# A change to a kernel

A Trainium2 kernel in raw Bass. Each change is traced through the code before it is run; then its result is given, and at the end why.

## The inputs

From the reference program:

~~~python
kernel_name = 'mk_pixart_seq_d2_seqx_r4_7b0447'
~~~

The reference program's inputs, by name, type and shape:

~~~text
x: float32 [8, 112, 256]
ctx_1024: float32 [8, 375, 256]
cond_1024: float32 [8, 256]
L0_xcond_Wq: float32 [256, 256]
L0_xcond_bq: float32 [256]
L0_xcond_Wkv: float32 [256, 512]
L0_xcond_bkv: float32 [512]
L0_xcond_Wp: float32 [256, 256]
L0_xcond_bp: float32 [256]
L0_xcond_Wss_q: float32 [256, 512]
L0_xcond_bss_q: float32 [512]
L0_xcond_Wss_kv: float32 [256, 512]
L0_xcond_bss_kv: float32 [512]
L1_xcond_ada_w: float32 [256, 1536]
L1_xcond_ada_b: float32 [1536]
L1_xcond_qkv_w: float32 [256, 768]
L1_xcond_qkv_b: float32 [768]
L1_xcond_self_o_w: float32 [256, 256]
L1_xcond_self_o_b: float32 [256]
L1_xcond_norm2_g: float32 [256]
L1_xcond_norm2_b: float32 [256]
L1_xcond_q_w: float32 [256, 256]
L1_xcond_q_b: float32 [256]
L1_xcond_kv_w: float32 [256, 512]
L1_xcond_kv_b: float32 [512]
L1_xcond_cross_o_w: float32 [256, 256]
L1_xcond_cross_o_b: float32 [256]
L1_xcond_mlp_w1: float32 [256, 1024]
L1_xcond_mlp_b1: float32 [1024]
L1_xcond_mlp_w2: float32 [1024, 256]
L1_xcond_mlp_b2: float32 [256]
~~~

## The kernel

This version passes the check below. Parts that the changes do not touch are left out, as marked.

~~~python
from contextlib import ExitStack
import numpy as np
import concourse.bass as bass
from concourse import mybir
F32 = mybir.dt.float32
BF16 = mybir.dt.bfloat16
ALU = mybir.AluOpType
ACT = mybir.ActivationFunctionType
AX_X = mybir.AxisListType.X
P = 128
B, T, L, C = 8, 112, 375, 256
H, D = 16, 16
CH = C // P
HC = P // D
HID = 4 * C
NH = HID // P
NT = 3
KT = L // NT
GH = 4
NG = H // GH
SCALE = float(D) ** -0.5
TERMS_K = [0, 1, 0, 1, 2, 0]
TERMS_Q = [0, 0, 1, 1, 0, 2]
NTERM = 6
DEEP = NTERM * D
AUG = DEEP + 3
QP = H * 2 * T + P - T
KW = H * L + 4
KRING = 3
NPROB = 6
NMAX = 6
BF_ONES = float(np.frombuffer(np.uint32(0x3F803F80).tobytes(), np.float32)[0])
SEQ = ([(0, b) for b in range(6)] + [(1, 0), (1, 1), (0, 6), (1, 2), (1, 3), (0, 7)]
       + [(1, 4), (1, 5), (2, 0), (2, 1), (2, 2), (1, 6), (1, 7)] + [(2, b) for b in range(3, 8)])
NA = len(SEQ)
POS = {a: i for i, a in enumerate(SEQ)}
def layer(i):
    return SEQ[i][0]
def batch(i):
    return SEQ[i][1]
def cross(i):
    return layer(i) != 1
def steps(i):
    return 12 if cross(i) else 4
def place(h):
    return h % HC * CH + h // HC
UNIT0 = [sum(steps(j) for j in range(i)) for i in range(NA + 1)]
CROSS = [i for i in range(NA) if cross(i)]
NC = len(CROSS)
CIDX = {i: n for n, i in enumerate(CROSS)}
SELF_NO = {i: n for n, i in enumerate(j for j in range(NA) if not cross(j))}
PRE = 16
START = [PRE + n for n in UNIT0]
END = START[NA]
STEP_OF = {START[i] + u: (i, u) for i in range(NA) for u in range(steps(i))}
def cross_start(ci):
    return START[CROSS[ci]] if ci >= 0 else {-1: 4, -2: 1, -3: 0}[ci]
LOAD = [0.0] * (END + 40)
TASKS = {}
def put(g, *task, cost=0.0):
    TASKS.setdefault(g, []).append(task)
    LOAD[g] += cost
    return g
def lightest(lo, hi, cost, *task):
    g = min(range(lo, hi + 1), key=lambda g: (LOAD[g] + 0.02 * (g - lo), g))
    return put(g, *task, cost=cost)
for i in range(NA):
    for u in range(steps(i)):
        LOAD[START[i] + u] += 0.2
MAX_AT, CHAIN_AT, N_AT, VALUES_AT, TAIL_AT, K_LAND = {}, {}, {}, {}, {}, {}
for i in range(NA):
    end = START[i + 1]
    if cross(i):
        VALUES_AT[i] = [[START[i] + 4, START[i] + 7, START[i] + 10, end + 1][u // 3] for u in range(12)]
    else:
        VALUES_AT[i] = [[START[i] + 3, end + 1][u // 2] for u in range(4)]
    for g in sorted(set(VALUES_AT[i])):
        LOAD[g] += 0.7 if cross(i) else 0.5
    nxt = steps(i + 1) if i + 1 < NA else 12
    TAIL_AT[i] = [end + 3, end + 5, end + (8 if nxt == 12 else 6)]
    if i == POS[1, 7]:
        TAIL_AT[i][2] = end + 6
    for g, cost in zip(TAIL_AT[i], (0.4, 0.2, 0.8)):
        LOAD[g] += cost
def after(g, us):
    while us > 0 and g < END:
        us -= max(LOAD[g] + 0.35, 0.6 if g >= 12 else 1.4)
        g += 1
    return g
def ahead(g, us):
    while us > 0 and g > PRE:
        g -= 1
        us -= max(LOAD[g] + 0.35, 0.6)
    return g
T_AT, K_AT, V_AT, STATS_AT, XNC_AT = {}, {}, {}, {}, {}
T_AT[0], K_AT[0], V_AT[0] = [1, 1], [2, 2], [3, 3, 6]
T_AT[1], K_AT[1] = [4, 4], [5, 5]
T_AT[2], K_AT[2] = [10, 11], [13, START[0] + 1]
COST = {"T": 0.24, "K": 1.05, "V": 0.8}
for kind, at in (("T", T_AT), ("K", K_AT), ("V", V_AT)):
    for ci, where in list(at.items()):
        for n, g in enumerate(where):
            put(g, kind, ci, n, cost=COST[kind])
for ci in range(3, NC):
    g = cross_start(ci - 2)
    T_AT[ci] = [put(g - 6, "T", ci, 0, cost=0.24), put(g - 5, "T", ci, 1, cost=0.24)]
for ci in range(3, NC):
    g = cross_start(ci - 2)
    k0 = put(max(g - 3, after(T_AT[ci][1], 2.2)), "K", ci, 0, cost=1.05)
    K_AT[ci] = [k0, put(max(g - 1, k0 + 2), "K", ci, 1, cost=1.05)]
for ci in range(1, NC):
    g = cross_start(ci - 1)
    V_AT[ci] = [put(g + 2 + n + n // 2, "V", ci, n, cost=0.8) for n in range(3)]
for ci in range(B):
    STATS_AT[ci] = [T_AT[ci][0] - 6 + t for t in range(3)] if ci > 2 else [5, 5, 5] if ci == 2 else [0, 0, 0]
    XNC_AT[ci] = 7 if ci == 2 else T_AT[ci][0] - 3 if ci > 2 else 0
NORM_AT, X_AT, Q_AT, KS_AT, VS_AT = {}, {}, {}, {}, {}
for b, (n, x) in enumerate([(0, 0), (0, 0), (2, 8), (3, 9)]):
    NORM_AT[0, b], X_AT[0, b] = n, put(x, "X", (0, b), 0, cost=0.2)
Q_AT[0, 0] = put(0, "Q", (0, 0), 0, cost=1.4)
Q_AT[0, 2] = put(12, "Q", (0, 2), 0, cost=1.4)
for b in range(4, 8):
    g = START[(b - 4) // 2] + 3 * (b % 2) - 2
    NORM_AT[0, b] = g
    x = max(g + 5, after(g + 3, 3.0))
    X_AT[0, b] = lightest(x, x + 1, 0.2, "X", (0, b), 0)
    if b % 2:
        x = max(X_AT[0, b] + 2, after(X_AT[0, b], 2.0))
        Q_AT[0, b - 1] = lightest(x, x + 3, 1.4, "Q", (0, b - 1), 0)
for lay in (1, 2, 3):
    for b in sorted(range(B), key=lambda b: POS[lay - 1, b]):
        i = POS[lay - 1, b]
        g = NORM_AT[lay, b] = TAIL_AT[i][2] + 1
        if lay < 3 and b % 2 == 0:
            g = NORM_AT[lay, b] = max(g, TAIL_AT[POS[lay - 1, b + 1]][2] - 2)
        if lay == 3 and b >= 6:
            X_AT[lay, b] = END
            put(END, "X", (lay, b), 0)
            NORM_AT[lay, b] = min(g, END) if b == 6 else END
            continue
        x = max(g + 5, after(g + 3, 3.0))
        X_AT[lay, b] = lightest(x, x + 1, 0.2, "X", (lay, b), 0)
        if lay < 3 and b % 2:
            x = max(X_AT[lay, b], X_AT[lay, b - 1])
            x = max(x + 2, after(x, 2.0))
            q = Q_AT[lay, b - 1] = lightest(x, x + 1, 1.4, "Q", (lay, b - 1), 0)
            if lay == 1:
                ks = max(q + 2, after(q, 3.8))
                ks = KS_AT[lay, b - 1] = lightest(ks, ks + 1, 1.4, "KS", (lay, b - 1), 0)
                for bb in (b - 1, b):
                    VS_AT[lay, bb] = lightest(x, ks + 2, 0.75, "VS", (lay, bb), 0)
B_AT = [START[0] + 7, START[2] + 3, START[4] + 8]
for n, g in enumerate(B_AT):
    put(g, "B", n, 0, cost=0.8)
A_AT = []
for n, (lo, hi) in enumerate([(5, 7), (8, 9), (10, 11), (12, 14)]):
    A_AT.append(lightest(START[0] + lo, START[0] + hi, 1.3, "A", n, 0))
A_AT.append(lightest(START[1] + 4, START[1] + 10, 1.3, "A", 4, 0))
for i in range(NA):
    if i == 0:
        CHAIN_AT[i], N_AT[i] = 12, 13
    else:
        N_AT[i] = min(START[i] - 4, ahead(START[i], 3.8 if cross(i - 1) else 5.6))
        CHAIN_AT[i] = min(N_AT[i] - 1, ahead(N_AT[i], 1.9 if i != NA - 2 else 0.0))
    put(N_AT[i], "N", i, 0, cost=0.1)
FILL_RANK = {k: n for n, k in enumerate(("N", "K", "X", "Q", "KS", "VS", "V", "T", "B", "A"))}
FILLS = {g: sorted(t, key=lambda f: FILL_RANK[f[0]]) for g, t in TASKS.items()}
FILL_NO = {}
for g in sorted(FILLS):
    for f in FILLS[g]:
        FILL_NO[f] = len(FILL_NO)
def invert(table, many=False):
    found = {}
    for key, where in sorted(table.items(), key=lambda kw: kw[1] if not many else kw[1][0]):
        for n, g in enumerate(where if many else [where]):
            found.setdefault(g, []).append((key, n) if many else key)
    return found
VALUES, TAILS, STATS = (invert(t, True) for t in (VALUES_AT, TAIL_AT, STATS_AT))
CHAINS, XNCS = invert(CHAIN_AT), invert(XNC_AT)
NORM_ORDER = sorted(NORM_AT, key=lambda p: (NORM_AT[p], FILL_NO["X", p, 0]))
NORM_NO = {p: n for n, p in enumerate(NORM_ORDER)}
NORMS = {}
for p in NORM_ORDER:
    NORMS.setdefault(NORM_AT[p], []).append(p)
PAIRS = sorted(Q_AT, key=lambda p: min(X_AT[p], X_AT[p[0], p[1] + 1]))
PAIR_NO = {p: n for n, p in enumerate(PAIRS)}
LAST_OF = {}
for p in PAIRS:
    readers = [("Q", p, 0)] + ([("KS", p, 0), ("VS", p, 0), ("VS", (1, p[1] + 1), 0)] if p[0] == 1 else [])
    LAST_OF[p] = max(readers, key=lambda f: FILL_NO[f])
JOBS = sorted((f for f in FILL_NO if f[0] in ("Q", "KS")), key=lambda f: FILL_NO[f])
JOB_NO = {f: n for n, f in enumerate(JOBS)}
SP_AT, SP_LOAD, SP_WANTS, ISSUED = {}, [0] * (END + 40), [], {}
def put_sp(g, *what, n=2):
    SP_AT.setdefault(g, []).append(what)
    SP_LOAD[g] += n
def spread_sp(g, *what):
    for part in range(3):
        while g >= PRE and (SP_LOAD[g] >= 2 or what[0] == "K" and (g in N_AT.values() or g + 1 in N_AT.values())
                            or what[1][0] == "KS" and any(h in N_AT.values() for h in range(g, g + 3))):
            g += 1
        put_sp(g, *what, part)
    ISSUED[what] = after(g, 3.8 if what[1][0] == "KS" else 3.0)
for i in range(NA):
    put_sp(N_AT[i], "N", i, 0, n=1)
for part in range(3):
    put_sp(6, "K", (1,), part)
SP_WANTS += [(max(K_AT[ci][1] + 2, after(K_AT[ci][1], 3.2)), (ci,)) for ci in range(2, NC)]
for f in JOBS[1:]:
    g = {"Q": Q_AT, "KS": KS_AT}[f[0]][f[1]]
    SP_WANTS.append((max(g + 2, after(g, 5.0)), f))
for g, key in sorted(SP_WANTS, key=lambda w: (w[0], len(w[1]))):
    spread_sp(g, "K" if len(key) == 1 else "J", key)
for g in SP_AT:
    SP_AT[g].sort(key=lambda w: w[0] != "N")
BUSY = [0.0] * (END + 40)
for i in range(NA):
    for g, cost in ((CHAIN_AT[i], 0.9), (N_AT[i], 0.2), (TAIL_AT[i][0], 0.7), (TAIL_AT[i][2], 0.45)):
        BUSY[g] += cost
for p, g in NORM_AT.items():
    BUSY[g] += 0.6
    BUSY[g + 2] += 0.35
for ci in range(NC):
    for g in K_AT[ci]:
        BUSY[g] += 0.6
    if 2 <= ci < B:
        for g in STATS_AT[ci]:
            BUSY[g] += 0.45
        BUSY[XNC_AT[ci]] += 1.0
for i in range(NA):
    last = CHAIN_AT[i] - 1
    if i == 0:
        MAX_AT[i] = [6 + k // 3 for k in range(12)] + [10, 10, 11, 11]
        for g in MAX_AT[i]:
            LOAD[g] += 0.18
            BUSY[g] += 0.55
        continue
    lay, b = SEQ[i]
    ready = max(ISSUED.get(("J", (kind, (lay, b - b % 2), 0)), 4) for kind in ("Q", "KS"))
    ci = CIDX.get(i)
    first = max(ISSUED.get(("K", (ci,)), 14), ready, last - 18) if cross(i) else max(ready, last - 10)
    if i >= NMAX:
        first = max(first, CHAIN_AT[i - NMAX] + 1)
    count = H if cross(i) else 4
    cost, pe = (0.55, 0.16) if cross(i) else (0.65, 0.25)
    chosen = []
    for k in range(count):
        g = min(range(first, last + 1), key=lambda g: (max(LOAD[g] + pe, BUSY[g] + cost) - max(LOAD[g], BUSY[g])
                                                       + 0.3 * max(0, chosen.count(g) - 1) + 0.2 * (g == last) + 0.005 * (g - first)))
        chosen.append(g)
        LOAD[g] += pe
        BUSY[g] += cost
    MAX_AT[i] = sorted(chosen)
MAXES, MAX_NO = invert(MAX_AT, True), {}
for g in sorted(MAXES):
    for m in MAXES[g]:
        MAX_NO[m] = len(MAX_NO)
RING = 4
BANK, COUNT = {}, {}
def take(use, bank):
    BANK[use], COUNT[use] = bank, sum(b == bank for b in BANK.values()) + 1
for g in range(END):
    for use in FILLS.get(g, []) + MAXES.get(g, []):
        take(use, len(BANK) % RING)
for n, use in enumerate([("X", (3, 6), 0), ("X", (3, 7), 0)]):
    if use not in BANK:
        take(use, n)
USES = [sum(b == bank for b in BANK.values()) for bank in range(RING)]
MODS = [1.0, 0.0, 1.0, 0.0, 0.0, 1.0, 0.0, 1.0]
Q_SCALE, Q_BIAS, KV_SCALE, KV_BIAS, MSA_SHIFT, MSA_SCALE, MLP_SHIFT, MLP_SCALE = range(8)
ADA_PART = [0, C, 3 * C, 4 * C]
ADA_GATE = [2 * C, 5 * C]
QKB0_LOADS, SMALL_LOADS = 4, 10
BUSY_BEHIND = {("X", (0, 1), 0): 12, ("Q", (0, 0), 0): 8, ("T", 0, 1): 16, ("K", 0, 1): 8, ("V", 0, 1): 8, ("T", 1, 1): 12, ("K", 1, 0): 8,
               ("N", 0, 0): 4, ("K", 2, 0): 8}
def wait(eng, sem, count):
    if count > 0:
        eng.wait_ge(sem, count)
class Shared:
    pass
class Semaphores:
    def __init__(self, nc):
        self.nc, self.all = nc, []
    def new(self, name):
        self.all.append(self.nc.alloc_semaphore(name))
        return self.all[-1]
    def __enter__(self):
        return self
    def __exit__(self, *_):
        self.nc.clear_and_free_semaphores(self.all)
        self.nc.all_engine_barrier()
def chunks(w):
    return w.rearrange("(k p) n -> p k n", p=P)
def allocate(nc, ctx):
    sh = Shared()
    def sb(name, shape, dt=F32):
        return ctx.enter_context(nc.sbuf_tensor(name, shape, dt))
    bank = [ctx.enter_context(nc.psum_tensor(f"bank{i}", [P, 512], F32)) for i in range(8)]
    sh.score, sh.score_t, sh.pv, sh.cx, sh.tb = bank[0:2], bank[2:4], bank[4], bank[5:7], bank[7]
    sh.ident, sh.ident_bf = sb("ident", [P, P]), sb("ident_bf", [P, P], BF16)
    sh.x = sb("x_tokens", [T, B, C])
    sh.ctx = [sb(f"ctx_tokens{r}", [KT, NT, C]) for r in range(2)]
    sh.ctx_stats, sh.ctx_mv, sh.ctx_rstd = (sb("ctx_stats", [KT, 2, NT, 6]), sb("ctx_mv", [KT, 2, NT, 2]), sb("ctx_rstd", [KT, 2, NT]))
    sh.ct = [sb(f"ctx_t{i}", [P, CH, L]) for i in range(2)]
    sh.wq = [sb("wq0", [P, CH, C]), sb("wqkv1", [P, CH, 3 * C])]
    sh.wq.append(sh.wq[0])
    sh.wkv = [sb("wkv0", [P, CH, 2 * C]), None, sb("wkv2", [P, CH, 2 * C])]
    sh.wo = [sb(f"wo{i}", [P, CH, C]) for i in range(3)]
    z = sb("late_space", [P, CH * 2 * HID + CH * B * T])
    sh.wss = z[:, 0:CH * 4 * C].rearrange("p (g k n) -> p g k n", g=2, k=CH)
# ... lines 311 to 354 left out
    sh.rden, sh.on, sh.ot = sb("rden", [T, H]), sb("on", [T, C]), sb("ot", [P, CH, T])
# ... lines 356 to 358 left out
def signals(sems):
    sg = Shared()
    sg.cond_in = sems.new("cond_in")
    sg.cond_psum = sems.new("cond_psum")
    sg.bmod_in = sems.new("bmod_in")
    sg.qkb0_in = sems.new("qkb0_in")
    sg.k_first_in = sems.new("k_first_in")
    sg.job_second_in = sems.new("job_second_in")
    sg.small_in = sems.new("small_in")
    sg.x_in0 = sems.new("x_in0")
    sg.x_in1 = sems.new("x_in1")
    sg.wss_kv_in = sems.new("wss_kv_in")
    sg.wss_q_in = sems.new("wss_q_in")
    sg.wada_in = sems.new("wada_in")
    sg.wlate_in = sems.new("wlate_in")
    sg.ada_in = sems.new("ada_in")
    sg.mlp_in = sems.new("mlp_in")
    sg.brow_in = sems.new("brow_in")
    sg.gate_dram = sems.new("gate_dram")
    sg.gate_m_in = sems.new("gate_m_in")
    sg.zeroed = sems.new("zeroed")
    sg.ident_set = sems.new("ident_set")
    sg.pads_set = sems.new("pads_set")
    sg.ones_set = sems.new("ones_set")
    sg.kself_set = sems.new("kself_set")
    sg.pv_zero = sems.new("pv_zero")
    sg.exp0 = sems.new("exp0")
    sg.silu_step = sems.new("silu_step")
    sg.silu_psum = sems.new("silu_psum")
    sg.silu_t_done = sems.new("silu_t_done")
    sg.mod_kv_psum = sems.new("mod_kv_psum")
    sg.mod_q_psum = sems.new("mod_q_psum")
    sg.mod_kv = sems.new("mod_kv")
    sg.mod_q = sems.new("mod_q")
    sg.mod_ada = sems.new("mod_ada")
    sg.bvw_done = sems.new("bvw_done")
    sg.bo_done = sems.new("bo_done")
    sg.gates_done = sems.new("gates_done")
    sg.fill_psum = sems.new("fill_psum")
    sg.st_psum = sems.new("st_psum")
    sg.s_psum = sems.new("s_psum")
    sg.pv_psum = sems.new("pv_psum")
    sg.tail1 = sems.new("tail1")
    sg.tail2 = sems.new("tail2")
    sg.tail3 = sems.new("tail3")
    sg.exp_done = sems.new("exp_done")
    sg.pv_read = sems.new("pv_read")
    sg.kp0_done = sems.new("kp0_done")
    sg.mid_done = sems.new("mid_done")
    sg.nm_step = sems.new("nm_step")
    sg.rden_done = sems.new("rden_done")
    sg.on_done = sems.new("on_done")
    sg.ot_done = sems.new("ot_done")
    sg.x_done = sems.new("x_done")
    sg.gated_done = sems.new("gated_done")
    sg.base_done = sems.new("base_done")
    sg.bog_done = sems.new("bog_done")
    sg.xn_stats = sems.new("xn_stats")
    sg.xn_aggr = sems.new("xn_aggr")
    sg.xn_veps, sg.cst_veps, sg.half_set, sg.base_m_done = (sems.new(n) for n in ("xn_veps", "cst_veps", "half_set", "base_m_done"))
    sg.xn_rstd = sems.new("xn_rstd")
    sg.xn_done = sems.new("xn_done")
    sg.cst_stats = sems.new("cst_stats")
    sg.cst_aggr = sems.new("cst_aggr")
    sg.cst_rstd = sems.new("cst_rstd")
    sg.xnc_done = sems.new("xnc_done")
    sg.job_step = sems.new("job_step")
    sg.h_psum = sems.new("h_psum")
    sg.y_psum = sems.new("y_psum")
    sg.hid_done = sems.new("hid_done")
    sg.y_step = sems.new("y_step")
    sg.stored = sems.new("stored")
    sg.ring_free = [sems.new(f"ring_free{i}") for i in range(RING)]
    sg.ctx_in = [sems.new(f"ctx_in{i}") for i in range(2)]
    sg.gate_in = [sems.new(f"gate_in{i}") for i in range(4)]
    sg.split = [sems.new(f"split{m}") for m in range(CH)]
    sg.k_in = [sems.new(f"k_in{i}") for i in range(KRING)]
    sg.job_in = [sems.new(f"job_in{i}") for i in range(2)]
    sg.nm_in = [sems.new(f"nm_in{i}") for i in range(2)]
    sg.stage_in = [sems.new(f"stage_in{i}") for i in range(6)]
    sg.q0_ordered, sg.k0_ordered, sg.late_ordered = sems.new("q0_ordered"), sems.new("k0_ordered"), sems.new("late_ordered")
    sg.wv_in = [sems.new(f"wv_in{i}") for i in range(3)]
    sg.wo_in = [sems.new(f"wo_in{i}") for i in range(3)]
    return sg
def wait_filled(eng, sg, fill):
    eng.wait_ge(sg.fill_psum, FILL_NO[fill] + 1)
def wait_read(eng, sg, fill):
    eng.wait_ge(sg.ring_free[BANK[fill]], COUNT[fill])
def wait_bank(eng, sg, use):
    wait(eng, sg.ring_free[BANK[use]], COUNT[use] - 1)
def bank_of(sh, use):
    return (sh.cx + sh.score)[BANK[use]]
def free_of(sg, use):
    return sg.ring_free[BANK[use]]
def by_dimension(w, c, at):
    return w[:, c, at:at + C].rearrange("p (m d h) -> p m d h", m=CH, h=HC)
def pair_of(p):
    return p[0], p[1] - p[1] % 2
def at_place(pos, b):
    return (2 * pos + b % 2) * T
def by_head(w, c):
    return w[:, c, :].rearrange("p (m h d) -> p m d h", m=CH, d=D)
def tensor_program(pe, sh, sg):
    def condition():
        pe.wait_ge(sg.ident_set, 1)
        pe.wait_ge(sg.cond_in, 16)
        for k in range(CH):
            last = pe.transpose(sh.cond_t[:, k, :], sh.cond[:, k * P:(k + 1) * P], sh.ident[0:B, 0:B])
        last.then_inc(sg.cond_psum, 1)
        pe.wait_ge(sg.ident_set, 2)
        keep_busy(18)
        pe.wait_ge(sg.silu_step, 3)
    def modulation(g, weights_in, psum):
        pe.wait_ge(weights_in, 16)
        for m in range(2):
            for k in range(CH):
                o = (m * CH + k) * B
                for kk in range(CH):
                    last = pe.matmul(sh.score[g][:, o:o + B], sh.wss[:, g, kk, m * C + k * P:m * C + (k + 1) * P],
                                     sh.silu_t[:, kk, :], start=kk == 0, stop=kk == CH - 1)
        last.then_inc(psum, 1)
# ... lines 480 to 498 left out
    def scores(i, k):
# ... lines 500 to 528 left out
        last.then_inc(sg.s_psum, 1)
    def values(i, u):
        n, b = UNIT0[i] + u, batch(i)
        g, t = (u // NT, u % NT) if cross(i) else (u, 0)
        rows = KT if cross(i) else T
        if u == 0:
            wait(pe, sg.pv_read, i)
            if i == 0:
                pe.wait_ge(sg.pv_zero, 1)
                pe.wait_ge(sg.ones_set, 5)
            if cross(i):
                for m in range(NT):
                    wait_read(pe, sg, ("V", CIDX[i], m))
            else:
                wait_read(pe, sg, ("VS", SEQ[i], 0))
        pe.wait_ge(sg.exp_done, n + 1)
        for j in range(GH):
            h = g * GH + j
            v = sh.v_sb[CIDX[i] % 2][0:rows, t, h, :] if cross(i) else sh.v_self[:, b % 4, h, :]
            last = pe.matmul(sh.pv[32 * j:32 * j + D + 1, g * T:(g + 1) * T], v, sh.prob[n % NPROB][0:rows, j * T:(j + 1) * T],
                             start=t == 0, stop=t == (NT - 1 if cross(i) else 0))
        last.then_inc(sg.pv_psum, 1)
# ... lines 551 to 569 left out
    def fill(f):
# ... lines 571 to 645 left out
        else:
            pe.wait_ge(sg.wo_in[i], 16)
            pe.wait_ge(sg.bvw_done, i + 1)
            for c in range(CH):
                last = pe.matmul(cx[0:T, 0:C], sh.bvw[:, c, :], sh.wo[i][:, c, :], start=c == 0, stop=c == CH - 1)
        last.then_inc(sg.fill_psum, 1)
    def first_matmuls(p, lo, hi):
        for m in range(lo, hi):
            n = NH * p + m
            wait(pe, sg.hid_done, n - 3)
            for c in range(CH):
                last = pe.matmul((sh.score + sh.score_t)[n % 4][:, 0:2 * T], sh.w1[:, c, m * P:(m + 1) * P],
                                 sh.xtm[:, c, 2 * p * T:2 * (p + 1) * T], start=c == 0, stop=c == CH - 1)
            last.then_inc(sg.h_psum, 1)
    def second_matmuls(p):
        for j in range(2):
            wait(pe, sg.y_step, 2 * (2 * (p - 1) + j) + 1)
            for m in range(NH):
                if j == 0:
                    pe.wait_ge(sg.hid_done, NH * p + m + 1)
                last = pe.matmul((sh.pv, sh.tb)[j][0:T, 0:C], sh.hid[p % 2][:, m, j * T:(j + 1) * T], sh.w2[:, m, :],
                                 start=m == 0, stop=m == NH - 1)
            last.then_inc(sg.y_psum, 1)
    def keep_busy(n):
        for _ in range(n):
            pe.matmul(sh.score_t[1][:, 0:P], sh.ident_bf[:, :], sh.ident_bf[:, :], start=True, stop=True)
# ... lines 672 to 676 left out
    for g in range(END):
# ... lines 678 to 689 left out
        for i, k in VALUES.get(g, []):
            values(i, k)
        for i, k in MAXES.get(g, [])[1:]:
            scores(i, k)
    last_a = NA - 1
    for k in (9, 10, 11):
        values(last_a, k)
    fill(("X", (3, 6), 0))
    pe.wait_ge(sg.mlp_in, 32)
# ... lines 699 to 724 left out
def x_modulation(sh, p, c):
    lay, b = p
    if lay == 2:
        return sh.g2[:, c:c + 1], sh.b2[:, c:c + 1]
    scale, bias = {0: (Q_SCALE, Q_BIAS), 1: (MSA_SCALE, MSA_SHIFT), 3: (MLP_SCALE, MLP_SHIFT)}[lay]
    return sh.mod[:, scale, c, b:b + 1], sh.mod[:, bias, c, b:b + 1]
def scalar_program(act, sh, sg, ins):
    def exponential(i, u):
        n = UNIT0[i] + u
        rows = KT if cross(i) else T
        act.wait_ge(sg.st_psum, n + 1)
        wait(act, sg.pv_psum, n + 1 - NPROB)
        act.activation(sh.prob[n % NPROB][0:rows, :], sh.score_t[n % 2][0:rows, 0:GH * T], ACT.Exp, scale=SCALE).then_inc(sg.exp_done, 1)
    def read_pv(i):
        act.wait_ge(sg.pv_psum, UNIT0[i + 1])
        wait(act, sg.tail1, i)
        act.activation(sh.pv_sb[:, :], sh.pv[:, 0:NG * T], ACT.Copy).then_inc(sg.pv_read, 1)
    def read_ot(i):
        act.wait_ge(sg.tail2, i + 1)
        act.activation(sh.ot[:, :, :], sh.tb[:, 0:CH * T].rearrange("p (c n) -> p c n", c=CH), ACT.Copy).then_inc(sg.ot_done, 1)
# ... lines 745 to 805 left out
    def hidden(p, lo, hi):
        for m in range(lo, hi):
            n = NH * p + m
            act.wait_ge(sg.h_psum, n + 1)
            if m == 0:
                wait(act, sg.y_psum, 2 * (p - 1))
            act.activation(sh.hid[p % 2][:, m, :], (sh.score + sh.score_t)[n % 4][:, 0:2 * T], ACT.Gelu_apprx_tanh,
                           bias=sh.bhid[:, m:m + 1]).then_inc(sg.hid_done, 1)
# ... lines 814 to 833 left out
    def load_context(ci):
        wait_filled(act, sg, ("T", ci - 2, 1))
        act.dma_start(sh.ctx[ci % 2][:, :, :], ins["ctx_1024"][ci % B].rearrange("(p t) c -> p t c", t=NT)).then_inc(sg.ctx_in[ci % 2], 16)
    weights_at = {7: (0, "wo"), 13: (2, "stage"), 15: (3, "stage"), START[0] + 3: (1, "wv"), START[0] + 9: (1, "wo"),
                  START[2] + 5: (4, "stage"), START[2] + 10: (5, "stage"), START[3] + 3: (2, "wv"), START[3] + 8: (2, "wo"),
                  START[6] + 1: (0, "mlp"), START[7] + 4: (1, "mlp")}
    context_at = {}
    for ci in range(2, NC):
        context_at[T_AT[ci - 2][1] + (ci > 2)] = ci
    first_small_loads(act, sh, sg, ins)
    act.wait_ge(sg.cond_psum, 1)
# ... lines 845 to 880 left out
def first_small_loads(act, sh, sg, ins):
    act.dma_start(sh.cond[:, :], ins["cond_1024"]).then_inc(sg.cond_in, 16)
    with sh.nc.allow_non_contiguous_dma(reason="the biases of the modulation, a few KB"):
        act.dma_start(sh.bmod[:, 2:4, :], ins["L0_xcond_bss_kv"].rearrange("(m k p) -> p m k", k=CH, p=P)).then_inc(sg.bmod_in, 16)
        act.dma_start(sh.bmod[:, 0:2, :], ins["L0_xcond_bss_q"].rearrange("(m k p) -> p m k", k=CH, p=P)).then_inc(sg.bmod_in, 16)
def load_head_bias(act, sh, sg, ins, n):
    v, at = [(ins["L0_xcond_bq"], 0), (ins["L0_xcond_bkv"], 0), (ins["L1_xcond_qkv_b"], 0),
             (ins["L1_xcond_qkv_b"], C), (ins["L1_xcond_q_b"], 0), (ins["L1_xcond_kv_b"], 0)][n]
    rows = v[at:at + C].rearrange("(k h d) -> k d h", k=CH, d=D)
    with sh.nc.allow_non_contiguous_dma(reason="biases, a few KB in all"):
        for k in range(CH):
            act.dma_start(sh.qkb[:, n, k:k + 1], rows[k]).then_inc(sg.qkb0_in if n < 2 else sg.small_in, 16)
def load_norm2(act, sh, sg, ins):
    with sh.nc.allow_non_contiguous_dma(reason="scale and bias of a norm"):
        act.dma_start(sh.g2[:, :], ins["L1_xcond_norm2_g"].rearrange("(k p) -> p k", p=P)).then_inc(sg.small_in, 16)
        act.dma_start(sh.b2[:, :], ins["L1_xcond_norm2_b"].rearrange("(k p) -> p k", p=P)).then_inc(sg.small_in, 16)
def load_bias_rows(sp, sh, sg, ins):
    nc = sh.nc
    with nc.allow_non_contiguous_dma(reason="biases, a few KB in all"):
        for n, (v, at) in enumerate([(ins["L0_xcond_bkv"], C), (ins["L1_xcond_qkv_b"], 2 * C), (ins["L1_xcond_kv_b"], C)]):
            sp.dma_start(sh.bv[:, n, :], v[at:at + C].rearrange("(k p) -> p k", p=P)).then_inc(sg.brow_in, 16)
        for n, v in enumerate([ins["L0_xcond_bp"], ins["L1_xcond_self_o_b"], ins["L1_xcond_cross_o_b"], ins["L1_xcond_mlp_b2"]]):
            sp.dma_start(sh.bo[:, n, :], v.partition_broadcast(T)).then_inc(sg.brow_in, 16)
def load_ada_biases(sp, sh, sg, ins):
    nc = sh.nc
    with nc.allow_non_contiguous_dma(reason="biases, a few KB in all"):
        sp.dma_start(sh.bhid[:, :], ins["L1_xcond_mlp_b1"].rearrange("(k p) -> p k", p=P)).then_inc(sg.ada_in, 16)
        for m, at in enumerate(ADA_PART):
            sp.dma_start(sh.bmod[:, 4 + m, :], ins["L1_xcond_ada_b"][at:at + C].rearrange("(k p) -> p k", p=P)).then_inc(sg.ada_in, 16)
        for g, at in enumerate(ADA_GATE):
            sp.dma_start(sh.bgate[:, g, :], ins["L1_xcond_ada_b"][at:at + C].partition_broadcast(B)).then_inc(sg.ada_in, 16)
def vector_program(dve, sh, sg):
    def silu():
        dve.wait_ge(sg.exp0, 1)
        dve.tensor_scalar(sh.den_t[:, :, :], sh.exp_t[:, :, :], 1.0, None, ALU.add).then_inc(sg.silu_step, 1)
        dve.wait_ge(sg.silu_step, 1)
        dve.reciprocal(sh.exp_t[:, :, :], sh.den_t[:, :, :]).then_inc(sg.silu_step, 1)
        dve.wait_ge(sg.silu_step, 2)
        dve.tensor_tensor(sh.silu_t[:, :, :], sh.cond_t, sh.exp_t[:, :, :], ALU.mult).then_inc(sg.silu_step, 1)
    def modulation(m0, bank, psum, done):
        dve.wait_ge(sg.bmod_in, 16 * 2)
        dve.wait_ge(psum, 1)
        for m in range(2):
            for k in range(CH):
                o = (m * CH + k) * B
                dve.tensor_scalar(sh.mod[:, m0 + m, k, :], bank[:, o:o + B], sh.bmod[:, m0 + m, k:k + 1], MODS[m0 + m],
                                  ALU.add, ALU.add).then_inc(done, 1)
    def read_first_x(p):
        f = ("X", p, 0)
        wait_filled(dve, sg, f)
        for c in range(CH):
            scale, bias = x_modulation(sh, p, c)
            last = dve.tensor_scalar(sh.xt[0][:, c, p[1] * T:(p[1] + 1) * T], bank_of(sh, f)[:, c * T:(c + 1) * T], scale, bias,
                                     ALU.mult, ALU.add)
        last.then_inc(free_of(sg, f), 1)
    def context_stats(i, t):
        r, j = i % 2, i % 2
        if t == 0:
            dve.wait_ge(sg.ctx_in[r], 16 * (i // 2 + 1))
        dve.bn_stats(sh.ctx_stats[:, j, t, :], sh.ctx[r][:, t, :]).then_inc(sg.cst_stats, 1)
        if t == NT - 1:
            wait(dve, sg.xnc_done, NT * (i - 1))
            dve.wait_ge(sg.cst_stats, NT * (i + 1))
            for k in range(NT):
                dve.bn_aggr(sh.ctx_mv[:, j, k, :], sh.ctx_stats[:, j, k, :]).then_inc(sg.cst_aggr, 1)
    def norm_context(ci):
        dve.wait_ge(sg.cst_rstd, ci + 1)
        for t in range(NT):
            dve.tensor_scalar(sh.ctx[ci % 2][:, t, :], sh.ctx[ci % 2][:, t, :], sh.ctx_mv[:, ci % 2, t, 0:1], sh.ctx_rstd[:, ci % 2, t:t + 1],
                              ALU.subtract, ALU.mult).then_inc(sg.xnc_done, 1)
    def norm_stats(p):
        lay, b = p
        n = NORM_NO[p]
        if lay == 0:
            dve.wait_ge(sg.x_in0 if b < 2 else sg.x_in1, 16)
        else:
            dve.wait_ge(sg.x_done, POS[lay - 1, b] + 1)
        dve.bn_stats(sh.st[:, n % 2, :], sh.x[:, b, :]).then_inc(sg.xn_stats, 1)
        dve.wait_ge(sg.xn_stats, n + 1)
        wait(dve, sg.xn_done, n - 1)
        dve.bn_aggr(sh.mv[:, n % 2, :], sh.st[:, n % 2, :]).then_inc(sg.xn_aggr, 1)
    def norm(p):
        lay, b = p
        n = NORM_NO[p]
        dve.wait_ge(sg.xn_rstd, n + 1)
        if n >= 3:
            wait_filled(dve, sg, ("X", NORM_ORDER[n - 3], 0))
        dve.tensor_scalar(sh.xn[n % 3][:, :], sh.x[:, b, :], sh.mv[:, n % 2, 0:1], sh.rstd[:, n % 2:n % 2 + 1],
                          ALU.subtract, ALU.mult).then_inc(sg.xn_done, 1)
    def maximum(i, k):
        n = MAX_NO[i, k]
        dve.wait_ge(sg.s_psum, n + 1)
        if cross(i):
            dve.tensor_reduce(sh.nmax[i % NMAX][:, place(k):place(k) + 1], bank_of(sh, (i, k))[0:T, 0:L], AX_X, ALU.max, negate=True).then_inc(free_of(sg, (i, k)), 1)
        else:
            dve.tensor_reduce(sh.nmax[i % NMAX][:, GH * k:GH * (k + 1)], bank_of(sh, (i, k))[0:T, 0:GH * T].rearrange("t (h k) -> t h k", k=T),
                              AX_X, ALU.max, negate=True).then_inc(free_of(sg, (i, k)), 1)
    def chain(i):
        nmax = sh.nmax[i % NMAX]
        for n in range(RING):
            wait(dve, sg.ring_free[n], max([COUNT[i, k] for k in range(H if cross(i) else 4) if BANK[i, k] == n], default=0))
        if i > 0:
            wait_filled(dve, sg, ("N", i - 1, 0))
        dve.tensor_copy(sh.nparts[:, 0, :], nmax[:, :]).then_inc(sg.nm_step, 1)
        dve.wait_ge(sg.nm_step, 4 * i + 1)
        dve.tensor_tensor(sh.nrest[:, :], nmax[:, :], sh.nparts[:, 0, :], ALU.subtract).then_inc(sg.nm_step, 1)
        dve.wait_ge(sg.nm_step, 4 * i + 2)
        dve.tensor_copy(sh.nparts[:, 1, :], sh.nrest[:, :]).then_inc(sg.nm_step, 1)
        dve.wait_ge(sg.nm_step, 4 * i + 3)
        dve.tensor_tensor(sh.nparts[:, 2, :], sh.nrest[:, :], sh.nparts[:, 1, :], ALU.subtract).then_inc(sg.nm_step, 1)
    def tail(i, step):
        if step == 0:
            dve.wait_ge(sg.tail1, i + 1)
            tp = sh.tb[0:T, :].rearrange("t (h e) -> t h e", e=32)
            dve.reciprocal(sh.rden[:, :], tp[:, :, D]).then_inc(sg.rden_done, 1)
            dve.wait_ge(sg.rden_done, i + 1)
            dve.tensor_tensor(sh.on[:, :].rearrange("t (h d) -> t h d", d=D), tp[:, :, 0:D],
                              sh.rden[:, :].rearrange("t (h o) -> t h o", o=1).broadcast_to([T, H, D]), ALU.mult).then_inc(sg.on_done, 1)
        elif step == 2:
            xb = sh.x[:, batch(i), :]
            dve.wait_ge(sg.tail3, i + 1)
            dve.wait_ge(sg.base_done, i + 1)
            if cross(i):
                dve.tensor_tensor(xb, sh.tb[0:T, 0:C], xb, ALU.add).then_inc(sg.x_done, 1)
            else:
                dve.tensor_tensor(sh.gated[:, :], sh.tb[0:T, 0:C], sh.gate_s[:, batch(i) % 4, :], ALU.mult).then_inc(sg.gated_done, 1)
                dve.wait_ge(sg.gated_done, SELF_NO[i] + 1)
                dve.tensor_tensor(xb, sh.gated[:, :], xb, ALU.add).then_inc(sg.x_done, 1)
    def read_n(i):
        f = ("N", i, 0)
        wait_filled(dve, sg, f)
        wait(dve, sg.nm_in[i % 2], 16 * (i // 2))
        dve.tensor_copy(sh.nm_t[i % 2][:, :], bank_of(sh, f)[0:3 * H, 0:T // 2].bitcast(BF16)).then_inc(free_of(sg, f), 1)
    def read(f):
        kind, i, n = f
        cx, free = bank_of(sh, f), free_of(sg, f)
        if kind == "K":
            dve.wait_ge(sg.kp0_done, CH * i + n + 1)
            wait(dve, sg.split[n], i)
            dve.scalar_tensor_tensor(sh.kr[:, n, :], cx[:, 0:L], sh.qkb[:, 2 * (0 if i < B else 2) + 1, n:n + 1], sh.kp[i % 2][:, 0, n, :],
                                     ALU.add, ALU.subtract).then_inc(free, 1)
        elif kind == "A":
            wait_filled(dve, sg, f)
            if i < 4:
                dve.wait_ge(sg.ada_in, 16 * 7)
                for m in (i,):
                    for k in range(CH):
                        o = (m * CH + k) * B
                        dve.tensor_scalar(sh.mod[:, 4 + m, k, :], cx[:, o:o + B], sh.bmod[:, 4 + m, k:k + 1], MODS[4 + m],
                                          ALU.add, ALU.add).then_inc(sg.mod_ada, 1)
                dve.wait_ge(sg.mod_ada, 2 * i + 2)
                dve.memset(sh.pause[:, :], 0.0).then_inc(free, 1)
            else:
                for g in range(2):
                    dve.tensor_tensor(sh.gates[:, g, :], cx[0:B, g * C:(g + 1) * C], sh.bgate[:, g, :], ALU.add).then_inc(sg.gates_done, 1)
                dve.wait_ge(sg.gates_done, 2)
                dve.memset(sh.pause[:, :], 0.0).then_inc(free, 1)
        elif kind == "B":
            wait_filled(dve, sg, f)
            dve.tensor_tensor(sh.bo[:, i, :], cx[0:T, 0:C], sh.bo[:, i, :], ALU.add).then_inc(free, 1)
    def read_late_x(p):
        f = ("X", p, 0)
        wait_filled(dve, sg, f)
        for c in range(CH):
            scale, bias = x_modulation(sh, p, c)
            last = dve.tensor_scalar(sh.xtm[:, c, p[1] * T:(p[1] + 1) * T], bank_of(sh, f)[:, c * T:(c + 1) * T], scale, bias,
                                     ALU.mult, ALU.add)
        last.then_inc(free_of(sg, f), 1)
    def finish(p):
        for j in range(2):
            b = 2 * p + j
            dve.wait_ge(sg.y_psum, b + 1)
            dve.wait_ge(sg.gate_m_in, 16)
            dve.wait_ge(sg.base_m_done, b + 1)
            dve.tensor_tensor(sh.yg[:, j, :], (sh.pv, sh.tb)[j][0:T, 0:C], sh.gate_m[:, b, :], ALU.mult).then_inc(sg.y_step, 1)
            dve.wait_ge(sg.y_step, 2 * b + 1)
            dve.tensor_tensor(sh.x[:, b, :], sh.yg[:, j, :], sh.x[:, b, :], ALU.add).then_inc(sg.y_step, 1)
    def split_first_job():
        f = JOBS[0]
        part = sh.part[0]
        wait_read(dve, sg, f)
        dve.tensor_copy(part[:, 0, :, :], sh.full[:, :, :]).then_inc(sg.job_step, 1)
        dve.wait_ge(sg.job_step, 1)
        dve.tensor_tensor(sh.rest[:, :, :], sh.full[:, :, :], part[:, 0, :, :], ALU.subtract).then_inc(sg.job_step, 1)
        dve.wait_ge(sg.job_step, 2)
        dve.tensor_copy(part[:, 1, :, :], sh.rest[:, :, :]).then_inc(sg.job_step, 1)
        dve.wait_ge(sg.job_step, 3)
        dve.tensor_tensor(part[:, 2, :, :], sh.rest[:, :, :], part[:, 1, :, :], ALU.subtract).then_inc(sg.job_step, 1)
    dve.memset(sh.pv[:, :], 0.0).then_inc(sg.pv_zero, 1)
    silu()
    for p in ((0, 0), (0, 1)):
        norm_stats(p)
    for p in ((0, 0), (0, 1)):
        norm(p)
    modulation(2, sh.score[1], sg.mod_kv_psum, sg.mod_kv)
    modulation(0, sh.score[0], sg.mod_q_psum, sg.mod_q)
    dve.wait_ge(sg.mod_q, 4)
    for p in ((0, 0), (0, 1)):
        read_first_x(p)
    for t in range(NT):
        context_stats(0, t)
    norm_context(0)
    split_first_job()
    for t in range(NT):
        context_stats(1, t)
    for g in range(END):
        for f in FILLS.get(g, []):
            if f[0] == "N":
                read_n(f[1])
        for i in CHAINS.get(g, []):
            chain(i)
        for i, k in MAXES.get(g, [])[:1]:
            maximum(i, k)
        for f in FILLS.get(g, []):
            read(f)
            if f == ("K", 0, 0):
                norm_context(1)
        for i, k in TAILS.get(g, []):
            tail(i, k)
        for p in NORMS.get(g, []):
            if NORM_NO[p] >= 2:
                norm_stats(p)
        for p in NORMS.get(g - 3, []):
            if NORM_NO[p] >= 2:
                norm(p)
        for i, k in MAXES.get(g, [])[1:]:
            maximum(i, k)
        for ci, t in STATS.get(g, []):
            if ci >= 2:
                context_stats(ci, t)
        for ci in XNCS.get(g, []):
            if ci >= 2:
                norm_context(ci)
    for p in NORMS.get(END - 3, []) + NORMS.get(END - 2, []) + NORMS.get(END - 1, []):
        norm(p)
    if NORM_AT[3, 6] == END:
        norm_stats((3, 6))
        norm((3, 6))
    read_late_x((3, 6))
    tail(NA - 1, 0)
    tail(NA - 1, 2)
    norm_stats((3, 7))
    norm((3, 7))
    read_late_x((3, 7))
    for p in range(4):
        finish(p)
def gpsimd_program(pool, sh, sg):
    def constants():
        for n, m in enumerate((sh.ident, sh.ident_bf)):
            pool.memset(m[:, :], 0.0).then_inc(sg.zeroed, 1)
            pool.wait_ge(sg.zeroed, n + 1)
            pool.affine_select(out=m[:, :], in_=m[:, :], compare_op=ALU.not_equal, fill=1.0,
                               base=0, pattern=[[-1, P]], channel_multiplier=1).then_inc(sg.ident_set, 1)
        pool.memset(sh.half[:, :], -0.5).then_inc(sg.half_set, 1)
        pool.wait_ge(sg.half_set, 1)
    def pads():
        for s in range(KRING):
            pool.memset(sh.k_st[s][0:DEEP, H * L:], 0.0).then_inc(sg.pads_set, 1)
        pool.memset(sh.q_all[0:DEEP, :, 2 * H * T:], 0.0).then_inc(sg.pads_set, 1)
    def ones(i):
        if i == 0:
            pool.wait_ge(sg.ident_set, 2)
        if i == 2:
            pool.wait_ge(sg.xn_rstd, sum(g < START[0] for g in NORM_AT.values()))
        pool.memset(sh.k_st[i][DEEP:AUG].bitcast(F32), BF_ONES).then_inc(sg.ones_set, 1)
    def value_ones():
        pool.wait_ge(sg.ones_set, 2)
        for s in range(2):
            pool.memset(sh.v_sb[s][:, :, :, D:D + 1], 1.0).then_inc(sg.ones_set, 1)
        pool.memset(sh.v_self[:, :, :, D:D + 1], 1.0).then_inc(sg.ones_set, 1)
    def self_constants():
        pool.wait_ge(sg.late_ordered, 2 * CH)
        pool.wait_ge(sg.bvw_done, 2)
        pool.memset(sh.k_self[DEEP:AUG].rearrange("p b n -> p (b n)").bitcast(F32), BF_ONES).then_inc(sg.kself_set, 1)
        pool.wait_ge(sg.kself_set, 1)
        pool.memset(sh.k_self[0:DEEP, :, 2 * H * T:], 0.0).then_inc(sg.kself_set, 1)
    def wide_bias(i):
        if i == 0:
            pool.wait_ge(sg.brow_in, 16 * 7)
        else:
            wait_filled(pool, sg, ("B", i - 1, 0))
        pool.tensor_copy(sh.bvw[:, :, :], sh.bv[:, i, :].rearrange("p (c o) -> p c o", o=1).broadcast_to([P, CH, T])).then_inc(sg.bvw_done, 1)
    def order(i):
        pool.wait_ge(sg.stage_in[i], 16)
        if i == 4:
            wait_filled(pool, sg, ("Q", (0, 6), 0))
        w, at = ((sh.wq[1], 0), (sh.wq[1], C), (sh.wq[2], 0), (sh.wkv[2], 0))[i - 2]
        for c in range(CH):
            pool.tensor_copy(by_dimension(w, c, at), by_head(sh.stage[i], c)).then_inc(sg.late_ordered, 1)
    def context_rstd(ci):
        pool.wait_ge(sg.cst_aggr, NT * (ci + 1))
        wait(pool, sg.cst_rstd, ci)
        pool.tensor_scalar(sh.ctx_veps[:, :], sh.ctx_mv[:, ci % 2, :, 1], 1e-5, None, ALU.add).then_inc(sg.cst_veps, 1)
        pool.wait_ge(sg.cst_veps, ci + 1)
        pool.tensor_tensor(sh.ctx_rstd[:, ci % 2, :], sh.ctx_veps[:, :], sh.half[0:KT, 0:NT], ALU.pow).then_inc(sg.cst_rstd, 1)
    def rstd(p):
        n = NORM_NO[p]
        pool.wait_ge(sg.xn_aggr, n + 1)
        wait(pool, sg.xn_rstd, n)
        pool.tensor_scalar(sh.veps[:, :], sh.mv[:, n % 2, 1:2], 1e-5 if p[0] == 0 else 1e-6, None, ALU.add).then_inc(sg.xn_veps, 1)
        pool.wait_ge(sg.xn_veps, n + 1)
        pool.tensor_tensor(sh.rstd[:, n % 2:n % 2 + 1], sh.veps[:, :], sh.half[0:T, 0:1], ALU.pow).then_inc(sg.xn_rstd, 1)
    def split_keys(ci, m):
        par = ci % 2
        wait_read(pool, sg, ("K", ci, m))
        pool.tensor_copy(sh.kp[par][:, 1, m, :], sh.kr[:, m, :]).then_inc(sg.mid_done, 1)
        pool.wait_ge(sg.mid_done, CH * ci + m + 1)
        pool.tensor_tensor(sh.kp[par][:, 2, m, :], sh.kr[:, m, :], sh.kp[par][:, 1, m, :], ALU.subtract).then_inc(sg.split[m], 1)
    def split_job(f):
        j = JOB_NO[f]
        full, part = sh.full, sh.part[j % 2]
        wait_read(pool, sg, f)
        wait(pool, sg.job_in[j % 2], 16 * NTERM * (j // 2))
        if j == 2:
            pool.wait_ge(sg.job_second_in, 16 * NTERM)
        pool.tensor_copy(part[:, 0, :, :], full[:, :, :]).then_inc(sg.job_step, 1)
        pool.wait_ge(sg.job_step, 4 * j + 1)
        pool.tensor_tensor(sh.rest[:, :, :], full[:, :, :], part[:, 0, :, :], ALU.subtract).then_inc(sg.job_step, 1)
        pool.wait_ge(sg.job_step, 4 * j + 2)
        pool.tensor_copy(part[:, 1, :, :], sh.rest[:, :, :]).then_inc(sg.job_step, 1)
        pool.wait_ge(sg.job_step, 4 * j + 3)
        pool.tensor_tensor(part[:, 2, :, :], sh.rest[:, :, :], part[:, 1, :, :], ALU.subtract).then_inc(sg.job_step, 1)
    def gated_base(b, gate, bo, done, bogs):
        pool.tensor_tensor(sh.bog[:, :], gate, bo, ALU.mult).then_inc(sg.bog_done, 1)
        pool.wait_ge(sg.bog_done, bogs)
        pool.tensor_tensor(sh.x[:, b, :], sh.x[:, b, :], sh.bog[:, :], ALU.add).then_inc(done, 1)
    def base(i):
        lay, b = SEQ[i]
        pool.wait_ge(sg.xn_done, NORM_NO[SEQ[i]] + 1)
        if b == 0:
            wait_read(pool, sg, ("B", lay, 0))
        if cross(i):
            pool.tensor_tensor(sh.x[:, b, :], sh.x[:, b, :], sh.bo[:, lay, :], ALU.add).then_inc(sg.base_done, 1)
        else:
            pool.wait_ge(sg.gate_in[b % 4], 16 * (b // 4 + 1))
            wait(pool, sg.base_done, i)
            gated_base(b, sh.gate_s[:, b % 4, :], sh.bo[:, 1, :], sg.base_done, SELF_NO[i] + 1)
    def mlp_base(b):
        pool.wait_ge(sg.xn_done, NORM_NO[3, b] + 1)
        pool.wait_ge(sg.gate_m_in, 16)
        if b > 0:
            pool.wait_ge(sg.base_m_done, b)
        gated_base(b, sh.gate_m[:, b, :], sh.bo[:, 3, :], sg.base_m_done, B + b + 1)
    constants()
    ones(0)
    ones(1)
    pool.wait_ge(sg.ones_set, 2)
    for p in ((0, 0), (0, 1)):
        rstd(p)
    context_rstd(0)
    pads()
    context_rstd(1)
    for g in range(END):
        if g == 6:
            value_ones()
            wide_bias(0)
        if g == START[0] + 1:
            ones(2)
            pool.wait_ge(sg.ones_set, KRING + 3)
        for p in NORMS.get(g - 1, []):
            if NORM_NO[p] >= 2:
                rstd(p)
        for f in FILLS.get(g, []):
            if f[0] == "K":
                split_keys(f[1], f[2])
            elif f[0] in ("Q", "KS") and f != JOBS[0]:
                split_job(f)
        for ci, t in STATS.get(g, []):
            if ci >= 2 and t == NT - 1:
                context_rstd(ci)
        if g in (B_AT[1] - 3, B_AT[2] - 3):
            wide_bias(B_AT.index(g + 3))
            if g == B_AT[1] - 3:
                self_constants()
        for at, i in ((START[0] + 4, 2), (START[0] + 8, 3), (START[3] + 4, 4), (START[3] + 9, 5)):
            if g == at:
                order(i)
        if g in STEP_OF:
            i, u = STEP_OF[g]
            if u == (3 if cross(i) else 1):
                base(i)
            if i >= NA - 4 and u == 6:
                mlp_base(i - (NA - 4))
    for p in NORMS.get(END - 1, []):
        rstd(p)
    if NORM_AT[3, 6] == END:
        rstd((3, 6))
    for b in range(4, 7):
        mlp_base(b)
    rstd((3, 7))
    mlp_base(7)
WHOLE = [t for t in range(NTERM) if TERMS_K[t] == 0]
RESTS = [t for t in range(NTERM) if TERMS_K[t] > 0]
def stack_first_job(eng, sh, sg, b, landed):
    for t, term in sorted(enumerate(TERMS_Q), key=lambda w: w[1]):
        if b == 0:
            eng.wait_ge(sg.job_step, (1, 3, 4)[term])
        rows = sh.q_all[t:DEEP:NTERM, 0, 0:H * 2 * T].rearrange("d (x n) -> d x n", n=2 * T)
        eng.dma_start(rows[:, :, b * T:(b + 1) * T], sh.part[0][:, term, :, b * T:(b + 1) * T]).then_inc(landed, 16)
def stack_first_keys(eng, sh, sg, m, terms):
    for t in terms:
        if TERMS_K[t] == 0:
            eng.wait_ge(sg.kp0_done, m + 1)
        else:
            eng.wait_ge(sg.split[m], 1)
        rows = sh.k_st[0][t:DEEP:NTERM, 0:H * L].rearrange("d (h x n) -> d h x n", x=CH, n=L)
        eng.dma_start(rows[:, :, m, :], sh.kp[0][:, TERMS_K[t], m, :]).then_inc(sg.k_first_in if m == 0 else sg.k_in[0], 16)
def stack_job(eng, sh, sg, f, part):
    j = JOB_NO[f]
    if f[0] == "Q":
        dest, terms = sh.q_all[:, f[1][1] // 2, 0:H * 2 * T], TERMS_Q
    else:
        dest, terms = sh.k_self[:, f[1][1] // 2 % 2, 0:H * 2 * T], TERMS_K
    for t in (2 * part, 2 * part + 1):
        eng.dma_start(dest[t:DEEP:NTERM, :].rearrange("d (h x) -> d h x", h=HC), sh.part[j % 2][:, terms[t], :, :]).then_inc(sg.job_in[j % 2], 16)
def sync_program(sp, sh, sg, ins, out, gate_rows):
    def load_keys(ci, part):
        if part == 0:
            if ci >= KRING:
                sp.wait_ge(sg.st_psum, UNIT0[CROSS[ci - KRING] + 1])
            for m in range(CH):
                sp.wait_ge(sg.split[m], ci + 1)
        for t in (2 * part, 2 * part + 1):
            sp.dma_start(sh.k_st[ci % KRING][t:DEEP:NTERM, 0:H * L].rearrange("d (h x) -> d h x", h=HC),
                         sh.kp[ci % 2][:, TERMS_K[t], :, :]).then_inc(sg.k_in[ci % KRING], 16)
    def load_job(f, part):
        if part == 0:
            if f[0] == "Q" and f[1][0] > 0:
                lay, b = f[1]
                sp.wait_ge(sg.st_psum, max(UNIT0[POS[lay - 1, b] + 1], UNIT0[POS[lay - 1, b + 1] + 1]))
            if f[0] == "KS" and f[1][1] >= 4:
                sp.wait_ge(sg.st_psum, max(UNIT0[POS[1, f[1][1] - 4] + 1], UNIT0[POS[1, f[1][1] - 3] + 1]))
            sp.wait_ge(sg.job_step, 4 * (JOB_NO[f] + 1))
        stack_job(sp, sh, sg, f, part)
    def load_maxima(i):
        wait_read(sp, sg, ("N", i, 0))
        b = batch(i)
        rows = sh.q_all[DEEP:AUG, b // 2, 0:H * 2 * T].rearrange("a (h x) -> a h x", h=H)
        sp.dma_start(rows[:, :, b % 2 * T:(b % 2 + 1) * T], sh.nm_t[i % 2][:, :]).then_inc(sg.nm_in[i % 2], 16)
    def load_gate(g):
        if g >= 4:
            sp.wait_ge(sg.x_done, POS[1, g - 4] + 1)
        sp.dma_start(sh.gate_s[:, g % 4, :], gate_rows[g, 0, :].partition_broadcast(T)).then_inc(sg.gate_in[g % 4], 16)
    def load_ctx(i):
        sp.dma_start(sh.ctx[i][:, :, :], ins["ctx_1024"][i].rearrange("(p t) c -> p t c", t=NT)).then_inc(sg.ctx_in[i], 16)
    x_in = ins["x"].rearrange("b n c -> n b c")
    sp.dma_start(sh.wss[:, 1, :, :], chunks(ins["L0_xcond_Wss_kv"])).then_inc(sg.wss_kv_in, 16)
    sp.dma_start(sh.wss[:, 0, :, :], chunks(ins["L0_xcond_Wss_q"])).then_inc(sg.wss_q_in, 16)
    sp.dma_start(sh.x[:, 0:2, :], x_in[:, 0:2, :]).then_inc(sg.x_in0, 16)
    load_ctx(0)
    sp.dma_start(sh.stage[0], chunks(ins["L0_xcond_Wq"])).then_inc(sg.stage_in[0], 16)
    sp.dma_start(sh.stage[1], chunks(ins["L0_xcond_Wkv"])[:, :, 0:C]).then_inc(sg.stage_in[1], 16)
    sp.dma_start(sh.wkv[0][:, :, C:], chunks(ins["L0_xcond_Wkv"])[:, :, C:]).then_inc(sg.wv_in[0], 16)
    load_ctx(1)
    sp.dma_start(sh.x[:, 2:B, :], x_in[:, 2:B, :]).then_inc(sg.x_in1, 16)
    load_bias_rows(sp, sh, sg, ins)
    for g in range(END):
        if g == 0:
            stack_first_job(sp, sh, sg, 0, sg.job_in[0])
        if g == 2:
            stack_first_keys(sp, sh, sg, 0, WHOLE)
            stack_first_keys(sp, sh, sg, 1, WHOLE + RESTS)
            stack_first_job(sp, sh, sg, 1, sg.job_second_in)
        for what in SP_AT.get(g, []):
            if what[0] == "K":
                load_keys(*what[1], what[2])
            elif what[0] == "J":
                load_job(what[1], what[2])
            else:
                load_maxima(what[1])
        if g == N_AT[0]:
            sp.dma_start(sh.wada[:, :, :], chunks(ins["L1_xcond_ada_w"])).then_inc(sg.wada_in, 16)
            load_ada_biases(sp, sh, sg, ins)
        if g == START[2] + 3:
            sp.wait_ge(sg.gates_done, 2)
            sp.dma_start(gate_rows, sh.gates[:, :, :]).then_inc(sg.gate_dram, 16)
        if g in (START[4] + 9, START[4] + 10):
            sp.wait_ge(sg.gate_dram, 16)
            for n in (0, 1) if g == START[4] + 9 else (2, 3):
                load_gate(n)
        if g in (START[11] + 4, START[12] + 4):
            load_gate(4 + 2 * (g == START[12] + 4))
            load_gate(5 + 2 * (g == START[12] + 4))
        if g == START[NA - 5] + 4:
            sp.wait_ge(sg.st_psum, max(UNIT0[POS[1, b] + 1] for b in range(4, B)))
            sp.dma_start(sh.gate_m, gate_rows[:, 1, :].partition_broadcast(T)).then_inc(sg.gate_m_in, 16)
    for b in range(B):
        sp.wait_ge(sg.y_step, 2 * b + 2)
        sp.dma_start(out[b], sh.x[:, b, :]).then_inc(sg.stored, 16)
    sp.wait_ge(sg.stored, 16 * B)
def build(nc, ins, out):
    gate_rows = nc.dram_tensor("gate_rows", (B, 2, C), F32, kind="Internal").ap()
    with ExitStack() as ctx:
        sh = allocate(nc, ctx)
        sh.nc = nc
        sems = ctx.enter_context(Semaphores(nc))
        sg = signals(sems)
        block = ctx.enter_context(nc.Block())
        @block.sync
        def _(sp):
            sync_program(sp, sh, sg, ins, out, gate_rows)
        @block.gpsimd
        def _(pool):
            gpsimd_program(pool, sh, sg)
        @block.scalar
        def _(act):
            scalar_program(act, sh, sg, ins)
        @block.vector
        def _(dve):
            vector_program(dve, sh, sg)
        @block.tensor
        def _(pe):
            tensor_program(pe, sh, sg)
_OUT = ((B, T, C), "float32")
def kernel(**inputs):
    import numpy as _np
    import concourse.bacc as _bacc
    from concourse import mybir as _mybir
    from concourse.bass_utils import run_bass_kernel_spmd as _run
    nc = _bacc.Bacc("TRN2", target_bir_lowering=False, num_devices=1)
    arrays, ins = {}, {}
    for name, value in inputs.items():
        a = _np.ascontiguousarray(value)
        arrays[f"in_{name}_dram"] = a
        ins[name] = nc.dram_tensor(f"in_{name}_dram", a.shape, _mybir.dt.from_np(a.dtype), kind="ExternalInput").ap()
    out = nc.dram_tensor("out_0_dram", _OUT[0], _mybir.dt.from_np(_np.dtype(_OUT[1])), kind="ExternalOutput").ap()
    build(nc, ins, out)
    r = _run(nc, [arrays], core_ids=[0])
    return r.results[0]["out_0_dram"]
~~~

## The check

Each version is built for the chip and then run in the instruction-level simulator with its race detector on. The run must end, and the outputs must be finite and agree with the reference within bounds. A version can fail by a data race, a semaphore race, a deadlock, NaN or inf, wrong values, a read of memory that it has not written, or a refusal by the build. The simulator fills memory that was never written with NaN and refuses most reads of bytes that still belong to an earlier tile.

## Change 1, to the kernel above

~~~diff
--- before.py
+++ after.py
@@ -112,7 +112,7 @@
     g = cross_start(ci - 1)
     V_AT[ci] = [put(g + 2 + n + n // 2, "V", ci, n, cost=0.8) for n in range(3)]
 for ci in range(B):
-    STATS_AT[ci] = [T_AT[ci][0] - 6 + t for t in range(3)] if ci > 2 else [5, 5, 5] if ci == 2 else [0, 0, 0]
+    STATS_AT[ci] = [T_AT[ci][0] - 7 + t for t in range(3)] if ci > 2 else [5, 5, 5] if ci == 2 else [0, 0, 0]
     XNC_AT[ci] = 7 if ci == 2 else T_AT[ci][0] - 3 if ci > 2 else 0
 NORM_AT, X_AT, Q_AT, KS_AT, VS_AT = {}, {}, {}, {}, {}
 for b, (n, x) in enumerate([(0, 0), (0, 0), (2, 8), (3, 9)]):
@@ -1141,7 +1141,8 @@
         if i == 0:
             pool.wait_ge(sg.ident_set, 2)
         if i == 2:
-            pool.wait_ge(sg.xn_rstd, sum(g < START[0] for g in NORM_AT.values()))
+            pool.wait_ge(sg.split[1], 2)
+            pool.wait_ge(sg.bvw_done, 1)
         pool.memset(sh.k_st[i][DEEP:AUG].bitcast(F32), BF_ONES).then_inc(sg.ones_set, 1)
     def value_ones():
         pool.wait_ge(sg.ones_set, 2)
@@ -1234,7 +1235,7 @@
         if g == 6:
             value_ones()
             wide_bias(0)
-        if g == START[0] + 1:
+        if g == 8:
             ones(2)
             pool.wait_ge(sg.ones_set, KRING + 3)
         for p in NORMS.get(g - 1, []):
~~~

### Trace

1. Hunks in order.
- Hunk 1: `STATS_AT[ci]` for ci 3..7 moves one step earlier. Touches `ctx_stats`, `ctx_mv`, `ctx_veps`, `ctx_rstd`, `ctx_in`, `cst_*`, and `BUSY`, so `MAX_AT` and `BANK`.
- Hunk 2: `ones(2)` drops the `xn_rstd` wait and waits on `split[1] >= 2` and `bvw_done >= 1`.
- Hunk 3: `ones(2)` and the `ones_set >= 6` wait move from g = 17 (`START[0] + 1`, PRE = 16) to g = 8.

2. Can the new waits be met at g = 8? `K_AT[0] = [2, 2]` and `K_AT[1] = [5, 5]`, so Pool issues `split_keys(0, 1)` at g = 2 and `split_keys(1, 1)` at g = 5, giving `split[1]` = 2. `wide_bias(0)` at g = 6 gives `bvw_done` = 1 after `brow_in >= 112`, which SP raises before its loop. Both producers precede g = 8 on Pool, so there is no cycle.

3. Counting `ones_set`. Increments: `ones(0)` 1, `ones(1)` 2, `value_ones` 3, 4, 5, `ones(2)` 6. PE runs `pe.wait_ge(sg.ones_set, 5)` in `values(0, 0)` to cover `v_sb` and `v_self`. Could the sixth increment stand in for one of the first five? The Trainium skill's GPSIMD Engine Reference warns that consecutive Pool instructions are no barrier between cores, and a semaphore ordering the memset after increment 5 removes the doubt.

4. Does the new wait give that order? `bvw_done` = 1 comes from the `bvw` copy, issued directly after the three `value_ones` memsets. The same reference says each core starts instruction N+1 once it finishes its own share of N, and an instruction completes only when all eight cores are done. `bvw` has shape `[P, CH, T]`, so every core has a share and has finished its memset shares first. Completion of the copy therefore follows increments 3 to 5, and `ones(2)` waits for it. The old wait worked through later `rstd` instructions; the new one uses the nearest later instruction. Value 5 means the first five increments.

5. Other outstanding Pool work at the memset. The instructions at g = 7 come between: `rstd(p)` for `NORMS[6]` (the layer-0 entries are 0, 0, 2, 3, then `START[0] - 2` = 14 onward, so none), fills K/Q at 7 (none: K at 2, 5, 13, 17; Q at 0, 12), and stats at 7 (none, see step 7). The memset follows `wide_bias(0)` directly.

6. Bytes of `k_st[2][96:99]`. `pads()` writes `k_st[s][0:DEEP, ...]`, partitions 0..95, and `load_keys` writes `t:DEEP:NTERM`, also below 96. Both are disjoint from 96..98. The later readers are in `scores_t`, which is left out; the write only moves earlier, and Pool now waits `ones_set >= 6` before `split_keys(2, ·)`, which gates `load_keys(2)` through `split[m] >= 3`. Whether `k_st[2]` shares bytes with an early buffer lies in the omitted part of `allocate`; the printed alias `late_space` holds `wss`, and no printed line puts `k_st` there.

7. Hunk 1 by numbers. START: 16, 28, 40, 52, 64, 76, 88 for i = 0..6. `T_AT[ci][0] = cross_start(ci-2) - 6`: ci = 3 gives 22, 4 gives 34, 7 gives 70. New stats: ci = 3 at 15, 16, 17; ci = 4 at 27, 28, 29; ci = 7 at 63, 64, 65. `XNC_AT` stays 19, 31, ..., 67.

8. Is the context load issued in time? `context_at[T_AT[ci-2][1] + (ci > 2)]`: ci = 3 at 5; ci = 4 at 12; ci = 5 at 23 + 1 = 24 against stats at 39; ci = 7 at 48 against 63. For ci = 3 to 7 DVE's `dve.wait_ge(sg.ctx_in[r], 16 * (i // 2 + 1))` points at a load 10 or more steps earlier, which itself waits only for fill ("T", ci-2, 1). No deadlock arises.

9. Reuse of the stats slots j = i % 2. `bn_stats` for ci overwrites the slot last read by `bn_aggr` of ci-2. DVE ran `norm_context(ci-1)` earlier (XNC 7 before 15, 19 before 27, 55 before 63), and it waited `cst_rstd >= ci`, which follows `cst_aggr >= 3·ci`. `bn_aggr` overwriting `ctx_mv` waits `xnc_done >= 3(i-1)`, and Pool's read of that slot finished before `cst_rstd` reached i-1. The context order 2, 3, ..., 7 is kept, so the counts `NT * (i + 1)` hold.

10. Pool side. `context_rstd(ci)` now runs at step 17, 29, ..., 65 and waits on DVE's `bn_aggr` of the same step. DVE work earlier in that step needs Pool work from earlier steps: `norm` at g needs `rstd` from g-2, and `read` K needs `split[n] >= i` from the previous context. At g = 17 DVE's read of ("K", 2, 1) precedes the stats, and Pool's `split_keys(2, 1)` precedes `context_rstd(3)`, so both queues agree.

11. `BUSY` shifts by 0.45 at some steps, changing the choices in `MAX_AT` within the unchanged range `first..last`. `MAX_NO`, `BANK` and `COUNT` are all derived afterwards, in order of g, with fills then maxima, and `wait_bank` and `chain` read those tables. Bank numbers may shift, but producers and readers use the same tables.

12. Weighing. No cycle and no unordered shared write appears in the printed lines. The riskiest new access is the `k_st[2]` memset and its sixth `ones_set` increment, closed by `pool.wait_ge(sg.bvw_done, 1)`. A smaller risk lies in the reshuffled maxima banks and the omitted allocation. The version is expected to pass.

Verdict before the run: it passes the check (chance of passing: 77 in 100).

### Result

The version passed the check.

## Why change 1 passed

A near version failed with a data race:

~~~text
RaceCondition: Serialization hazard (Pool instruction with Q7 core 6 writing SBUF partitions 96-111 then Pool instruction with Q7 core 0 writing SBUF partitions 96-111): the earlier instruction is Pool instruction #42 and engine Pool is only synchronized with Pool instructions through #37 when the current instruction issues; two Q7 cores both reading, or both writing, the same 16 SBUF partitions at the same time can corrupt data and hang the Pool engine (seen on trn2 hardware). Make the Pool engine wait for the earlier instruction's completion before it issues the current one.
Earlier instruction:
[cut]
~~~

From that version to this one:

~~~diff
--- before.py
+++ after.py
@@ -1142,5 +1142,6 @@
             pool.wait_ge(sg.ident_set, 2)
         if i == 2:
-            pool.wait_ge(sg.xn_rstd, sum(g < 8 for g in NORM_AT.values()))
+            pool.wait_ge(sg.split[1], 2)
+            pool.wait_ge(sg.bvw_done, 1)
         pool.memset(sh.k_st[i][DEEP:AUG].bitcast(F32), BF_ONES).then_inc(sg.ones_set, 1)
     def value_ones():
~~~

Hunk 3 pulls `ones(2)` to g = 8, so its memset on `k_st[2][DEEP:AUG]` lands close behind other Pool writes. The operand starts at partition 96 (`DEEP` = 6·16), so Q7 core 0 writes partitions 96-111. A Pool instruction that starts at partition 0 and reaches 96 uses core 6 there. The deciding rule comes from the message: two cores may not both write, or both read, the same 16 partitions unless Pool has waited for the earlier instruction. Disjoint bytes do not help.

The near version waited on `xn_rstd >= sum(g < 8 ...)` = 4 (entries 0, 0, 2, 3). That is `rstd((0, 3))` at g = 4, so the wait adds nothing: at g = 5, after `split_keys(1, ·)`, Pool already waits on a later instruction of its own through `pool.wait_ge(sg.cst_veps, ci + 1)` in `context_rstd(2)`. Five instructions follow that one and stay unsynchronized, which matches the gap from #37 to #42. They are the `ALU.pow` of `context_rstd(2)` and, at g = 6, the three memsets of `value_ones` and the copy of `wide_bias(0)`. The message does not name which one is #42.

Here `pool.wait_ge(sg.bvw_done, 1)` waits on the last Pool instruction before the memset, the `bvw` copy, and `split[1] >= 2` covers the key splits. In the original, the memset sat at g = 17 behind `xn_rstd >= 5`, from `rstd((0, 4))` at g = 15. Whether `bvw_done` alone suffices is not run.

On a chip. No chip run of this version is shown, and a pass in the simulator leaves that open.

The trace in hindsight. Step 4 decided it: `bvw_done` marks the last Pool instruction ahead of the memset, and step 5 confirmed that none lies between. The trace justified this by the `ones_set` count. It never named the hazard in the message, core 0 against core 6 on partitions 96-111. Step 6 closed on disjoint bytes, which that rule ignores.

A recount of the trace's step numbers for ci = 3 to 7 finds no false value.

Step 4 had the shape of `bvw` from the printed `broadcast_to([P, CH, T])`, while step 6 relied on left-out readers. The pass settles, for the simulator, the alias doubt and the reshuffled banks of step 11.

To carry over. When a Pool instruction whose operand starts at a nonzero partition is moved, check that a wait that Pool has passed before it, or an explicit drain, covers the last Pool instruction in which another core writes (for a write) or reads (for a read) those 16 partitions. A wait count recomputed for the new step can point at an instruction that is too old.
